# A change to a kernel

A Trainium2 kernel in raw Bass. Each change is traced through the code before it is run; then its result is given, and at the end why.

## The inputs

From the reference program:

~~~python
kernel_name = 'mk_xattn_ffn_d1_seqx_r4_76f07a'
~~~

The reference program's inputs, by name, type and shape:

~~~text
x: float32 [4, 1024, 256]
ctx_1024: float32 [4, 77, 256]
L0_xattn_Wq: float32 [256, 256]
L0_xattn_bq: float32 [256]
L0_xattn_Wk: float32 [256, 16]
L0_xattn_bk: float32 [16]
L0_xattn_Wv: float32 [256, 16]
L0_xattn_bv: float32 [16]
L0_xattn_Wo: float32 [256, 256]
L0_xattn_bo: float32 [256]
L0_ffn_W1: float32 [256, 1024]
L0_ffn_b1: float32 [1024]
L0_ffn_W2: float32 [1024, 256]
L0_ffn_b2: float32 [256]
~~~

## The kernel

This version passes the check below. Parts that the changes do not touch are left out, as marked.

~~~python
import concourse.bass as bass
from concourse import mybir
from contextlib import ExitStack
F32 = mybir.dt.float32
F32R = mybir.dt.float32r
ALU = mybir.AluOpType
ACT = mybir.ActivationFunctionType
AX = mybir.AxisListType
P = 128
NB, SEQ, D = 4, 1024, 256
KEYS = 77
HEADS, DH = 16, 16
FF = 1024
BLK = 512
NT = BLK // P
NBLK = NB * SEQ // BLK
BLK_PER_B = SEQ // BLK
KC = D // P
FC = FF // P
HH = P // DH
HALVES = HEADS // HH
GH = HH // 2
SROW = HH * KEYS
GROUPS = HEADS // GH
GD = GH * DH
GROW = GH * KEYS
PC = -(-SROW // P)
PW = PC * P
PAIRS = 3
UNITS = HALVES * NT
# ... lines 31 to 36 stand in the diff
    out_blk = out.rearrange("b (c t p) d -> (b c) p t d", t=NT, p=P)
    stack = ExitStack()
    def sb(name, shape, dt=F32):
        return stack.enter_context(nc.sbuf_tensor(name, shape, dt))
    def sem(name):
        return stack.enter_context(nc.semaphore(name))
    def f(ap):
        return ap.bitcast(F32)
    with stack:
        ident = sb("ident", [P, P])
        wq = sb("wq", [P, 2, KC, D], F32R)
        wo = sb("wo", [P, 2, KC, D], F32R)
        w1 = sb("w1", [P, 2, KC, FF], F32R)
        w2 = sb("w2", [P, 2, FC, D], F32R)
        bq_sb = sb("bq_sb", [GD, GROUPS])
        b1_sb = sb("b1_sb", [P, FC])
        bk_sb = sb("bk_sb", [P, 1])
        bo_bc = sb("bo_bc", [P, D])
        b2_bc = sb("b2_bc", [P, D])
        bv_bc = sb("bv_bc", [KEYS, DH])
        eps_sb = sb("eps_sb", [P, 1])
        k_rep = sb("k_rep", [P, 2, NB * KEYS])
        v_rows = sb("v_rows", [P, PC, 2, NB, DH])
        p_mask = sb("p_mask", [P, HH])
        k_mask = sb("k_mask", [P, GH])
        v_mask = sb("v_mask", [P, 2, PAIRS, GH])
        k_cur = sb("k_cur", [P, 2, GH, KEYS], F32R)
        v_cur = sb("v_cur", [P, 2, PAIRS, 2, P], F32R)
        x_sb = sb("x_sb", [P, NT, D])
        xb = sb("xb", [P, NT, D])
        xn = sb("xn", [P, NT, D])
        xnT = sb("xnT", [P, 2, KC, BLK], F32R)
        qT = sb("qT", [P, GROUPS, BLK], F32R)
        s_sub = sb("s_sub", [P, 2, PW])
        e_f = sb("e_f", [P, 2, PW])
        pT = sb("pT", [P, 2, HALVES, PC, BLK], F32R)
        att = sb("att", [P, HALVES, BLK])
        attT = sb("attT", [P, 2, HALVES, BLK], F32R)
        smax = sb("smax", [P, 2, HH])
        x2 = sb("x2", [P, NT, D])
        x2b = sb("x2b", [P, NT, D])
        xn2 = sb("xn2", [P, NT, D])
        x2nT = sb("x2nT", [P, 2, KC, BLK], F32R)
        h_f = sb("h_f", [P, 2, BLK])
        st = [sb(f"st{n}", [P, NT, 6]) for n in (1, 2)]
        mv = [sb(f"mv{n}", [P, NT, 2]) for n in (1, 2)]
        nmean = [sb(f"nmean{n}", [P, NT]) for n in (1, 2)]
        lnv = [sb(f"lnv{n}", [P, NT]) for n in (1, 2)]
        rstd = [sb(f"rstd{n}", [P, NT]) for n in (1, 2)]
        y2 = [sb(f"y2_{n}", [P, NT]) for n in (1, 2)]
        vy2 = [sb(f"vy2_{n}", [P, NT]) for n in (1, 2)]
        corr = [sb(f"corr{n}", [P, NT]) for n in (1, 2)]
        istd = [sb(f"istd{n}", [P, NT]) for n in (1, 2)]
        with ExitStack() as early:
            def tmp(name, shape):
                return early.enter_context(nc.sbuf_tensor(name, shape, F32))
            w1_raw = tmp("w1_raw", [P, KC, FF])
            w2_raw = tmp("w2_raw", [P, FC, D])
            wo_raw = tmp("wo_raw", [P, KC, D])
            wq_raw = tmp("wq_raw", [P, KC, D])
            ctx_sb = tmp("ctx_sb", [KEYS, NB, D])
            ctxT = tmp("ctxT", [P, KC, NB * KEYS])
            wk_raw = tmp("wk_raw", [P, KC, DH])
            wk_rep = tmp("wk_rep", [P, KC, HH, DH])
            wv_sb = tmp("wv_sb", [P, KC, DH])
            v_f = tmp("v_f", [KEYS, NB, DH])
            v_all = tmp("v_all", [KEYS, 2, NB, DH])
        hT = sb("hT", [P, 2, FC, BLK], F32R)
        sel = x2b[0:KEYS, :, :].rearrange("k t d -> k (t d)")[:, 0:PW]
        s_ps = stack.enter_context(nc.psum_tensor("s_ps", [P, 4, 512], F32))
        t_ps = stack.enter_context(nc.psum_tensor("t_ps", [P, 2, 512], F32))
        g_ps = stack.enter_context(nc.psum_tensor("g_ps", [P, 2, 512], F32))
        t_flat = t_ps[:, :, :].rearrange("p a b -> p (a b)")
        kv_loaded, wk_loaded = sem("kv_loaded"), sem("wk_loaded")
        kv_bias_loaded, bias_loaded, ffn_bias_loaded = sem("kv_bias_loaded"), sem("bias_loaded"), sem("ffn_bias_loaded")
        wq_loaded, wo_loaded = sem("wq_loaded"), sem("wo_loaded")
# ... lines 113 to 119 stand in the diff
        lnv_done = [sem(f"lnv{n}_done") for n in (1, 2)]
        rstd_done = [sem(f"rstd{n}_done") for n in (1, 2)]
        refined = [sem(f"refined{n}") for n in (1, 2)]
        xn_done, xn2_done = sem("xn_done"), sem("xn2_done")
        xb_done, x2b_done = sem("xb_done"), sem("x2b_done")
        xnT_ps, xnT_hi, xnT_lo = sem("xnT_ps"), sem("xnT_hi"), sem("xnT_lo")
# ... lines 126 to 137 stand in the diff
                      w1[:, LO, c, h * 512:(h + 1) * 512], w1_loaded) for c in range(KC) for h in range(2)]
        w2_pieces = [(w2_raw[:, c:c + 2, :], w2[:, HI, c:c + 2, :], w2[:, LO, c:c + 2, :], w2_loaded)
                     for c in range(0, FC, 2)]
        pieces = w1_pieces + w2_pieces
        assert len(pieces) == UNITS
# ... lines 143 to 148 stand in the diff
            eng.dma_start(wq_raw[:, :, :], Wq.rearrange("(c p) n -> p c n", p=P)).then_inc(wq_loaded, 16)
            for h in range(HH):
                eng.dma_start(bk_sb[h * DH:(h + 1) * DH, :], bk.rearrange("(d a) -> d a", a=1)).then_inc(kv_bias_loaded, 16)
            eng.dma_start(bv_bc[:, :], bv.partition_broadcast(KEYS)).then_inc(kv_bias_loaded, 16)
            eng.dma_start(bq_sb[:, :], bq.rearrange("(g p) -> p g", p=GD), allow_slow_non_contiguous=True).then_inc(bias_loaded, 16)
            eng.dma_start(bo_bc[:, :], bo.partition_broadcast(P)).then_inc(bias_loaded, 16)
            eng.dma_start(wo_raw[:, :, :], Wo.rearrange("(c p) n -> p c n", p=P)).then_inc(wo_loaded, 16)
            eng.dma_start(w1_raw[:, :, :], W1.rearrange("(c p) n -> p c n", p=P)).then_inc(w1_loaded, 16)
            eng.dma_start(w2_raw[:, :, :], W2.rearrange("(c p) n -> p c n", p=P)).then_inc(w2_loaded, 16)
            eng.dma_start(b1_sb[:, :], b1.rearrange("(m p) -> p m", p=P), allow_slow_non_contiguous=True).then_inc(ffn_bias_loaded, 16)
            eng.dma_start(b2_bc[:, :], b2.partition_broadcast(P)).then_inc(ffn_bias_loaded, 16)
# ... lines 160 to 167 stand in the diff
            load_next(0)
            load_next(1)
            store(0)
            with eng.Fori(2, NBLK - 1) as i:
# ... lines 172 to 179 stand in the diff
                n = len(steps) * len(PASSES)
                j = 0
                for s in steps:
                    for a, b in PASSES:
# ... lines 184 to 195 stand in the diff
                        lambda b, c: xnT[:, b, c, :], range(KC)).then_inc(q_ps, 1)
            def scores(u):
                hf, t = divmod(u, NT)
                for j in range(2):
                    for a in (HI, LO):
                        last = nc.tensor.matmul(s_ps[:, 2 * (u % 2) + j, 0:GROW],
                                                qT[:, 2 * hf + j, t * P:(t + 1) * P],
                                                k_cur[:, a, :, :].rearrange("p h k -> p (h k)"),
                                                start=(a == HI), stop=(a == LO))
                last.then_inc(score_ps, 1)
# ... lines 206 to 226 stand in the diff
                    eng.wait_ge(sub_done, 8 * i + k + 1)
                    if k >= 1:
                        eng.wait_ge(e_done, 8 * i + k)
                    for c in range(PC):
                        last = nc.tensor.transpose(t_flat[:, c * P:(c + 1) * P],
                                                   s_sub[:, k % 2, c * P:(c + 1) * P], ident[:, :])
                    last.then_inc(subT_ps, 1)
                    if k + 2 < UNITS:
                        scores(k + 2)
                eng.wait_ge(v_ready, i + 1)
# ... lines 237 to 251 stand in the diff
                    eng.wait_ge(xnT_lo, 2 * (i + 2))
                eng.wait_ge(att_lo, 2 * (i + 1))
                for tp in range(2):
                    for t in (2 * tp, 2 * tp + 1):
                        last = mm3(t_ps[:, tp, (t % 2) * D:(t % 2 + 1) * D],
                                   lambda a, c: attT[:, a, c, t * P:(t + 1) * P],
                                   lambda b, c: wo[:, b, c, :], range(KC))
                    last.then_inc(o_ps, 1)
# ... lines 260 to 282 stand in the diff
            last.then_inc(setup_pe, 1)
            for b in range(NB):
                for c in range(KC):
                    last = nc.tensor.matmul(s_ps[0:KEYS, 3, b * DH:(b + 1) * DH],
# ... lines 287 to 298 stand in the diff
                                        sel[:, c * P:(c + 1) * P],
                                        v_all[:, :, :, :].rearrange("k a b d -> k (a b d)"),
                                        start=True, stop=True)
            last.then_inc(setup_pe, 1)
            eng.wait_ge(q_lo, GROUPS)
            eng.wait_ge(k_ready, 1)
# ... lines 305 to 321 stand in the diff
            eng.dma_start(wk_raw[:, :, :], Wk.rearrange("(c p) n -> p c n", p=P)).then_inc(wk_loaded, 16)
            eng.dma_start(wv_sb[:, :, :], Wv.rearrange("(c p) n -> p c n", p=P)).then_inc(wk_loaded, 16)
            eng.preload_act_table_set("natural_log_exp_and_others")
            def inv_std(n, i):
                eng.wait_ge(nmean_done[n], i + 1)
                nc.scalar.activation(lnv[n][:, :], mv[n][:, :, 1], ACT.Ln, bias=eps_sb[:, :]).then_inc(lnv_done[n], 1)
                eng.wait_ge(lnv_done[n], i + 1)
                nc.scalar.activation(rstd[n][:, :], lnv[n][:, :], ACT.Exp, scale=-0.5).then_inc(rstd_done[n], 1)
            def rows_high(dst, ps_done, done, i):
                for c in range(KC):
                    eng.wait_ge(ps_done, 2 * i + c + 1)
                    nc.scalar.activation(dst[:, HI, c, :], t_ps[:, c, :], ACT.Copy).then_inc(done, 1)
            def query_high(i, m):
                eng.wait_ge(q_ps, 2 * i + m + 1)
                for j in range(2):
                    nc.scalar.activation(qT[0:GD, 2 * m + j, :], s_ps[j * GD:(j + 1) * GD, m, :], ACT.Identity,
# ... lines 338 to 345 stand in the diff
                                     bias=b1_sb[:, k:k + 1]).then_inc(hf_done, 1)
            def step(i, ffn, more):
                for k in range(UNITS):
                    if ffn:
                        hidden(i - 1, k)
                    hf, t = divmod(k, NT)
                    eng.wait_ge(subT_ps, 8 * i + k + 1)
                    src = t_flat[:, 0:PW].rearrange("p (c t) -> p c t", t=P)
# ... lines 354 to 360 stand in the diff
                        raw, high, _, loaded = pieces[k]
                        eng.wait_ge(loaded, 16)
                        nc.scalar.activation(high, raw, ACT.Copy).then_inc(w_hi, 1)
                if more:
                    inv_std(0, i + 1)
                for g in range(4):
                    num, den = group_part(g)
                    hf = g // 2
                    eng.wait_ge(pv_ps, 4 * i + g + 1)
                    nc.scalar.activation(att[num, hf, :], s_ps[den, g, :], ACT.Ln).then_inc(log_done, 1)
                    eng.wait_ge(log_done, 4 * i + g + 1)
                    nc.scalar.activation(att[num, hf, :], att[num, hf, :], ACT.Exp, scale=-1.0).then_inc(inv_done, 1)
                    if g == 2:
                        att_high(i, 0)
                if more:
                    rows_high(xnT, xnT_ps, xnT_hi, i + 1)
                att_high(i, 1)
                if more:
                    query_high(i + 1, 0)
                    inv_std(1, i)
                    query_high(i + 1, 1)
                else:
                    inv_std(1, i)
                rows_high(x2nT, x2nT_ps, x2nT_hi, i)
            def att_high(i, hf):
                eng.wait_ge(att_done, 4 * i + 2 * hf + 2)
# ... lines 387 to 393 stand in the diff
            nc.scalar.activation(k_rep[:, HI, :].bitcast(F32R), s_ps[:, 2, 0:NB * KEYS], ACT.Identity,
                                 bias=bk_sb[:, :]).then_inc(setup_act, 1)
            eng.wait_ge(wq_loaded, 16)
            nc.scalar.activation(wq[:, HI, :, :], wq_raw[:, :, :], ACT.Copy).then_inc(w_hi, 1)
            rows_high(xnT, xnT_ps, xnT_hi, 0)
            eng.wait_ge(wo_loaded, 16)
            nc.scalar.activation(wo[:, HI, :, :], wo_raw[:, :, :], ACT.Copy).then_inc(w_hi, 1)
# ... lines 401 to 403 left out
            step(0, False, True)
            eng.wait_ge(ffn_bias_loaded, 32)
            step(1, True, True)
            with eng.Fori(2, NBLK - 1) as i:
                step(i, True, True)
            step(NBLK - 1, True, False)
            for k in range(FC):
                hidden(NBLK - 1, k)
        @block.vector
        def _(eng):
            def stats(n, src, i, tiles):
                for t in tiles:
                    nc.vector.bn_stats(st[n][:, t, :], src[:, t, :]).then_inc(stats_done[n], 1)
            def moments(n, i):
                for t in range(NT):
                    nc.vector.bn_aggr(mv[n][:, t, :], st[n][:, t, :]).then_inc(aggr_done[n], 1)
                eng.wait_ge(aggr_done[n], 4 * (i + 1))
                nc.vector.tensor_scalar(nmean[n][:, :], mv[n][:, :, 0], -1.0, None, ALU.mult).then_inc(nmean_done[n], 1)
            def normed(n, dst, src, done, i):
                eng.wait_ge(rstd_done[n], i + 1)
                nc.vector.tensor_tensor(y2[n][:, :], rstd[n][:, :], rstd[n][:, :], ALU.mult).then_inc(refined[n], 1)
                eng.wait_ge(refined[n], 4 * i + 1)
                nc.vector.scalar_tensor_tensor(vy2[n][:, :], mv[n][:, :, 1], EPS, y2[n][:, :],
                                               ALU.add, ALU.mult).then_inc(refined[n], 1)
                eng.wait_ge(refined[n], 4 * i + 2)
                nc.vector.tensor_scalar(corr[n][:, :], vy2[n][:, :], -0.5, 1.5, ALU.mult, ALU.add).then_inc(refined[n], 1)
                eng.wait_ge(refined[n], 4 * i + 3)
                nc.vector.tensor_tensor(istd[n][:, :], rstd[n][:, :], corr[n][:, :], ALU.mult).then_inc(refined[n], 1)
                eng.wait_ge(refined[n], 4 * i + 4)
                for t in range(NT):
                    nc.vector.tensor_scalar(dst[:, t, :], src[:, t, :], nmean[n][:, t:t + 1],
                                            istd[n][:, t:t + 1], ALU.add, ALU.mult).then_inc(done, 1)
            def rows_low(dst, high_done, done, i):
                for c in range(KC):
                    eng.wait_ge(high_done, 2 * i + c + 1)
                    nc.vector.tensor_tensor(dst[:, LO, c, :], t_ps[:, c, :], f(dst[:, HI, c, :]),
                                            ALU.subtract).then_inc(done, 1)
            def query_low(i, m):
                for j in range(2):
                    g = 2 * m + j
                    eng.wait_ge(q_hi, GROUPS * i + g + 1)
                    nc.vector.scalar_tensor_tensor(qT[GD:P, g, :], s_ps[j * GD:(j + 1) * GD, m, :],
# ... lines 446 to 451 stand in the diff
                                        e_f[:, k % 2, :].rearrange("p (c t) -> p c t", t=P),
                                        f(pT[:, HI, hf, :, t * P:(t + 1) * P]), ALU.subtract).then_inc(p_lo, 1)
            def att_low(i, hf):
                eng.wait_ge(att_hi, 2 * i + hf + 1)
# ... lines 456 to 476 stand in the diff
                        eng.wait_ge(subT_ps, 8 * i + k - 1)
                    eng.wait_ge(max_done, 8 * i + k + 1)
# ... lines 479 to 496 stand in the diff
                    num, _ = group_part(g)
                    eng.wait_ge(inv_done, 4 * i + g + 1)
                    nc.vector.tensor_tensor(att[num, g // 2, :], s_ps[num, g, :], att[num, g // 2, :],
                                            ALU.mult).then_inc(att_done, 1)
                    if g == 2:
                        att_low(i, 0)
                if more:
# ... lines 504 to 534 stand in the diff
            moments(0, 0)
            normed(0, xn, x_sb, xn_done, 0)
            eng.wait_ge(kv_bias_loaded, 16 * (HH + 1))
# ... lines 538 to 546 stand in the diff
            nc.vector.scalar_tensor_tensor(k_rep[:, LO, :].bitcast(F32R), s_ps[:, 2, 0:NB * KEYS], bk_sb[:, :],
                                           k_rep[:, HI, :], ALU.add, ALU.subtract).then_inc(setup_dve, 1)
            eng.wait_ge(w_hi, 1)
            nc.vector.tensor_tensor(wq[:, LO, :, :], wq_raw[:, :, :], f(wq[:, HI, :, :]),
                                    ALU.subtract).then_inc(w_lo, 1)
            rows_low(xnT, xnT_hi, xnT_lo, 0)
            eng.wait_ge(w_hi, 2)
            nc.vector.tensor_tensor(wo[:, LO, :, :], wo_raw[:, :, :], f(wo[:, HI, :, :]),
                                    ALU.subtract).then_inc(w_lo, 1)
            eng.wait_ge(bias_loaded, 32)
            query_low(0, 0)
            query_low(0, 1)
            eng.wait_ge(setup_pe, 4)
            nc.vector.tensor_copy(v_rows[:, 0:4, :, :, :].rearrange("p c a b d -> p (c a b d)"),
# ... lines 561 to 573 stand in the diff
                return nc.gpsimd.tensor_tensor(dst[:, :, :], src[:, :, :],
                                               row[:, :].unsqueeze(1).broadcast_to([P, NT, D]), ALU.add)
            def keys(i):
                b = i // BLK_PER_B
                for a in (HI, LO):
                    last = nc.gpsimd.tensor_tensor(
                        k_cur[:, a, :, :], k_rep[:, a, bass.ds(b * KEYS, KEYS)].unsqueeze(1).broadcast_to([P, GH, KEYS]),
                        k_mask[:, :].unsqueeze(2).broadcast_to([P, GH, KEYS]), ALU.mult)
                last.then_inc(k_ready, 1)
            def values(i):
                b = i // BLK_PER_B
                for gg in range(2):
                    num, _ = group_part(gg)
                    for a in (HI, LO):
                        last = nc.gpsimd.tensor_tensor(
                            v_cur[:, gg, :, a, num].rearrange("p j (h d) -> p j h d", d=DH),
                            v_rows[:, 2 * gg:2 * gg + PAIRS, a, bass.ds(b, 1), :].broadcast_to([P, PAIRS, GH, DH]),
                            v_mask[:, gg, :, :].unsqueeze(3).broadcast_to([P, PAIRS, GH, DH]), ALU.mult)
# ... lines 592 to 609 stand in the diff
                    eng.wait_ge(pv_ps, 4 * (i + 1))
                    values(i + 1)
# ... lines 612 to 617 stand in the diff
                                    base=0, pattern=[[-1, P]], channel_multiplier=1).then_inc(setup_pool, 1)
            nc.gpsimd.memset(sel[:, SROW:PW], 0.0)
# ... lines 620 to 625 stand in the diff
            nc.gpsimd.affine_select(out=p_mask[:, :], in_=p_mask[:, :], compare_op=ALU.is_ge, fill=0.0,
                                    base=0, pattern=[[-DH, HH]], channel_multiplier=1).then_inc(setup_pool, 1)
            row = [[2 * P - GROW, 2], [P, PAIRS], [-KEYS, GH]]
            nc.gpsimd.affine_select(out=v_mask[:, :, :, :], in_=v_mask[:, :, :, :], compare_op=ALU.is_ge, fill=0.0,
                                    base=0, pattern=row, channel_multiplier=1).then_inc(setup_pool, 1)
            eng.wait_ge(setup_pool, 6)
            nc.gpsimd.affine_select(out=p_mask[:, :], in_=p_mask[:, :], compare_op=ALU.is_ge, fill=0.0,
                                    base=DH - 1, pattern=[[DH, HH]], channel_multiplier=-1).then_inc(setup_pool, 1)
# ... lines 634 to 637 left out
            nc.gpsimd.tensor_tensor(k_mask[:, :], p_mask[:, 0:GH], p_mask[:, GH:HH], ALU.add).then_inc(setup_pool, 1)
            for gg in range(2):
                _, den = group_part(gg)
                for a in (HI, LO):
                    dst = v_cur[:, gg, :, a, den].rearrange("p j (h d) -> p j h d", d=DH)
# ... lines 643 to 654 stand in the diff
            step(1, True, True, False)
# ... lines 656 to 665 stand in the diff
    import numpy as _np
    import concourse.bacc as _bacc
    from concourse import mybir as _mybir
    from concourse.bass_utils import run_bass_kernel_spmd as _run
    nc = _bacc.Bacc("TRN2", target_bir_lowering=False, num_devices=1)
# ... lines 671 to 675 left out
    out = nc.dram_tensor("out_dram", (NB, SEQ, D), F32, kind="ExternalOutput").ap()
# ... lines 677 to 679 left out
~~~

## The check

Each version is built for the chip and then run in the instruction-level simulator with its race detector on. The run must end, and the outputs must be finite and agree with the reference within bounds. A version can fail by a data race, a semaphore race, a deadlock, NaN or inf, wrong values, a read of memory that it has not written, or a refusal by the build. The simulator fills memory that was never written with NaN and refuses most reads of bytes that still belong to an earlier tile.

## Change 1, to the kernel above

~~~diff
--- before.py
+++ after.py
@@ -31,6 +31,10 @@
 SCALE = float(DH) ** -0.5
 EPS = 1e-5
 HI, LO = 0, 1
+POOL_UNITS = (1, 3, 5)
+STAT_UNITS = (1, 3, 5, 6)
+POOL_HIDDEN = (3, 6)
+WARM = (9, 5, 6)
 PASSES = ((HI, HI), (LO, HI), (HI, LO))
 def xattn_ffn(nc, x, ctx, Wq, bq, Wk, bk, Wv, bv, Wo, bo, W1, b1, W2, b2, out):
     x_blk = x.rearrange("b (c t p) d -> (b c) p t d", t=NT, p=P)
@@ -113,7 +117,8 @@
         w1_loaded, w2_loaded = sem("w1_loaded"), sem("w2_loaded")
         x_loaded, out_stored = sem("x_loaded"), sem("out_stored")
         setup_pool, setup_dve, setup_act, setup_pe = (sem(f"setup_{e}") for e in ("pool", "dve", "act", "pe"))
-        w_hi, w_lo = sem("w_hi"), sem("w_lo")
+        wk_repeated = sem("wk_repeated")
+        w_hi, w_lo, w_lo_pool = sem("w_hi"), sem("w_lo"), sem("w_lo_pool")
         stats_done = [sem(f"stats{n}_done") for n in (1, 2)]
         aggr_done = [sem(f"aggr{n}_done") for n in (1, 2)]
         nmean_done = [sem(f"nmean{n}_done") for n in (1, 2)]
@@ -126,12 +131,14 @@
         q_ps, q_hi, q_lo = sem("q_ps"), sem("q_hi"), sem("q_lo")
         k_ready, v_ready = sem("k_ready"), sem("v_ready")
         score_ps, max_done, sub_done = sem("score_ps"), sem("max_done"), sem("sub_done")
-        subT_ps, p_hi, e_done, p_lo = sem("subT_ps"), sem("p_hi"), sem("e_done"), sem("p_lo")
+        subT_ps, p_hi, e_done = sem("subT_ps"), sem("p_hi"), sem("e_done")
+        p_lo, p_lo_pool = sem("p_lo"), sem("p_lo_pool")
         pv_ps, log_done, inv_done, att_done = sem("pv_ps"), sem("log_done"), sem("inv_done"), sem("att_done")
         att_hi, att_lo = sem("att_hi"), sem("att_lo")
         o_ps, x2_done = sem("o_ps"), sem("x2_done")
         x2nT_ps, x2nT_hi, x2nT_lo = sem("x2nT_ps"), sem("x2nT_hi"), sem("x2nT_lo")
         h_ps, h_hi, hf_done, h_lo = sem("h_ps"), sem("h_hi"), sem("hf_done"), sem("h_lo")
+        h_hi_pool = sem("h_hi_pool")
         y_ps, out_done = sem("y_ps"), sem("out_done")
         block = stack.enter_context(nc.Block())
         w1_pieces = [(w1_raw[:, c, h * 512:(h + 1) * 512], w1[:, HI, c, h * 512:(h + 1) * 512],
@@ -143,6 +150,11 @@
         def group_part(g):
             a = (g % 2) * 64
             return slice(a, a + 64), slice(64 - a, 128 - a)
+        def prob_low_done(i, k):
+            before = [u for u in POOL_UNITS if u < k]
+            if k in POOL_UNITS:
+                return p_lo_pool, len(POOL_UNITS) * i + len(before) + 1
+            return p_lo, (UNITS - len(POOL_UNITS)) * i + k - len(before) + 1
         @block.sync
         def _(eng):
             eng.dma_start(x_sb[:, :, :], x_blk[0]).then_inc(x_loaded, 16)
@@ -160,8 +172,8 @@
             def load_next(i):
                 eng.wait_ge(xb_done, i + 1)
                 eng.dma_start(x_sb[:, :, :], x_blk[i + 1]).then_inc(x_loaded, 16)
-            def store(i):
-                for tp in range(2):
+            def store(i, pairs=range(2)):
+                for tp in pairs:
                     eng.wait_ge(out_done, 2 * i + tp + 1)
                     eng.dma_start(out_blk[i][:, 2 * tp:2 * tp + 2, :],
                                   x2b[:, 2 * tp:2 * tp + 2, :]).then_inc(out_stored, 16)
@@ -172,8 +184,11 @@
                 load_next(i)
                 store(i - 1)
             store(NBLK - 2)
-            store(NBLK - 1)
-            eng.wait_ge(out_stored, 32 * NBLK)
+            store(NBLK - 1, [0])
+            for t in range(2, NT):
+                eng.wait_ge(out_done, 2 * (NBLK - 1) + t)
+                eng.dma_start(out_blk[NBLK - 1][:, t, :], x2b[:, t, :]).then_inc(out_stored, 16)
+            eng.wait_ge(out_stored, 32 * NBLK + 16)
         @block.tensor
         def _(eng):
             def mm3(o, lhs, rhs, steps):
@@ -184,12 +199,14 @@
                         last = nc.tensor.matmul(o, lhs(a, s), rhs(b, s), start=(j == 0), stop=(j == n - 1))
                         j += 1
                 return last
-            def transpose_rows(src, done):
-                for c in range(KC):
-                    for t in range(NT):
-                        last = nc.tensor.transpose(t_ps[:, c, t * P:(t + 1) * P],
-                                                   src[:, t, c * P:(c + 1) * P], ident[:, :])
-                    last.then_inc(done, 1)
+            def transpose_rows(src, src_done, done, i):
+                for t in range(NT):
+                    eng.wait_ge(src_done, 4 * i + t + 1)
+                    for c in range(KC):
+                        tr = nc.tensor.transpose(t_ps[:, c, t * P:(t + 1) * P],
+                                                 src[:, t, c * P:(c + 1) * P], ident[:, :])
+                        if t == NT - 1:
+                            tr.then_inc(done, 1)
             def queries():
                 for m in range(KC):
                     mm3(s_ps[:, m, :], lambda a, c: wq[:, a, c, m * P:(m + 1) * P],
@@ -206,21 +223,22 @@
             def ffn_in(k):
                 mm3(g_ps[:, k % 2, :], lambda a, c: w1[:, a, c, k * P:(k + 1) * P],
                     lambda b, c: x2nT[:, b, c, :], range(KC)).then_inc(h_ps, 1)
-            def ffn_out(tp, ps=g_ps, waits=None):
-                def hidden_rows(a, k, t):
-                    if waits is not None and t == 2 * tp and a == HI:
+            def ffn_out(t, ps=g_ps, waits=None):
+                def hidden_rows(a, k):
+                    if waits is not None and a == HI:
                         eng.wait_ge(h_lo, waits + k + 1)
                     return hT[:, a, k, t * P:(t + 1) * P]
-                for t in (2 * tp, 2 * tp + 1):
-                    last = mm3(ps[:, tp, (t % 2) * D:(t % 2 + 1) * D],
-                               lambda a, k: hidden_rows(a, k, t),
-                               lambda b, k: w2[:, b, k, :], range(FC))
-                last.then_inc(y_ps, 1)
-            def step(i, ffn, more):
+                mm3(ps[:, t // 2, (t % 2) * D:(t % 2 + 1) * D], hidden_rows,
+                    lambda b, k: w2[:, b, k, :], range(FC)).then_inc(y_ps, 1)
+            def step(i, ffn, more, ffn_before=True):
                 if ffn:
                     eng.wait_ge(x2nT_lo, 2 * i)
+                    if not ffn_before:
+                        eng.wait_ge(w_lo_pool, len(pieces))
                 for k in range(UNITS):
                     if ffn:
+                        if k == 1 and ffn_before:
+                            eng.wait_ge(out_done, 2 * (i - 1))
                         if k >= 2:
                             eng.wait_ge(hf_done, 8 * (i - 1) + k - 1)
                         ffn_in(k)
@@ -237,15 +255,17 @@
                 for g in range(4):
                     hf, gg = divmod(g, 2)
                     if gg == 0:
-                        eng.wait_ge(p_lo, 8 * i + NT * (hf + 1))
+                        for last_unit in (max(u for u in range(NT * (hf + 1)) if (u in POOL_UNITS) == pool)
+                                          for pool in (False, True)):
+                            eng.wait_ge(*prob_low_done(i, last_unit))
                     mm3(s_ps[:, g, :], lambda a, j: v_cur[:, gg, j, a, :],
                         lambda b, j: pT[:, b, hf, 2 * gg + j, :], range(PAIRS)).then_inc(pv_ps, 1)
                 if more:
-                    eng.wait_ge(xn_done, 4 * (i + 2))
-                    transpose_rows(xn, xnT_ps)
+                    transpose_rows(xn, xn_done, xnT_ps, i + 1)
                 if ffn:
                     eng.wait_ge(h_lo, 8 * i)
                     ffn_out(0)
+                    ffn_out(1)
                 if not ffn:
                     eng.wait_ge(w_lo, 2)
                 if more:
@@ -260,23 +280,31 @@
                 if more:
                     queries()
                 if ffn:
-                    ffn_out(1)
-                eng.wait_ge(xn2_done, 4 * (i + 1))
-                transpose_rows(xn2, x2nT_ps)
+                    ffn_out(2)
+                transpose_rows(xn2, xn2_done, x2nT_ps, i)
                 if more:
                     eng.wait_ge(q_lo, GROUPS * (i + 2))
                     eng.wait_ge(k_ready, i + 2)
                     scores(0)
+                if ffn:
+                    ffn_out(3)
+                if more:
                     scores(1)
+            def keep_warm(n):
+                for _ in range(n):
+                    nc.tensor.matmul(g_ps[:, 1, 0:P], ident[:, :], ident[:, :], start=True, stop=True)
             eng.wait_ge(setup_pool, 2)
+            keep_warm(WARM[0])
             eng.wait_ge(kv_loaded, 16)
             for c in range(KC):
                 for b in range(NB):
                     last = nc.tensor.transpose(s_ps[:, c, b * KEYS:(b + 1) * KEYS],
                                                ctx_sb[:, b, c * P:(c + 1) * P], ident[0:KEYS, 0:KEYS])
             last.then_inc(setup_pe, 1)
+            keep_warm(WARM[1])
             eng.wait_ge(setup_act, 1)
-            eng.wait_ge(setup_dve, 2)
+            eng.wait_ge(setup_dve, 1)
+            eng.wait_ge(wk_repeated, 1)
             for c in range(KC):
                 last = nc.tensor.matmul(s_ps[:, 2, 0:NB * KEYS], wk_rep[:, c, :, :].rearrange("p h d -> p (h d)"),
                                         ctxT[:, c, :], start=(c == 0), stop=(c == KC - 1))
@@ -287,12 +315,12 @@
                                             ctxT[:, c, b * KEYS:(b + 1) * KEYS], wv_sb[:, c, :],
                                             start=(c == 0), stop=(c == KC - 1))
             last.then_inc(setup_pe, 1)
-            eng.wait_ge(xn_done, 4)
-            transpose_rows(xn, xnT_ps)
+            transpose_rows(xn, xn_done, xnT_ps, 0)
+            keep_warm(WARM[2])
             eng.wait_ge(xnT_lo, 2)
             eng.wait_ge(w_lo, 1)
             queries()
-            eng.wait_ge(setup_dve, 5)
+            eng.wait_ge(setup_dve, 4)
             eng.wait_ge(setup_pool, 4)
             for c in range(PC):
                 last = nc.tensor.matmul(g_ps[:, c // 4, (c % 4) * P:(c % 4 + 1) * P],
@@ -305,17 +333,20 @@
             scores(0)
             scores(1)
             step(0, False, True)
-            step(1, True, True)
+            step(1, True, True, False)
             with eng.Fori(2, NBLK - 1) as i:
                 step(i, True, True)
             step(NBLK - 1, True, False)
             eng.wait_ge(x2nT_lo, 2 * NBLK)
             for k in range(FC):
+                if k == 1:
+                    eng.wait_ge(out_done, 2 * (NBLK - 1))
                 if k >= 2:
                     eng.wait_ge(hf_done, 8 * (NBLK - 1) + k - 1)
                 ffn_in(k)
             ffn_out(0, t_ps, 8 * (NBLK - 1))
-            ffn_out(1, t_ps)
+            for t in range(1, NT):
+                ffn_out(t, t_ps)
         @block.scalar
         def _(eng):
             eng.dma_start(ctx_sb[:, :, :], ctx.rearrange("b k d -> k b d")).then_inc(kv_loaded, 16)
@@ -338,8 +369,9 @@
                                          bias=bq_sb[:, 2 * m + j:2 * m + j + 1]).then_inc(q_hi, 1)
             def hidden(i, k):
                 eng.wait_ge(h_ps, 8 * i + k + 1)
-                nc.scalar.activation(hT[:, HI, k, :], g_ps[:, k % 2, :], ACT.Relu,
-                                     bias=b1_sb[:, k:k + 1]).then_inc(h_hi, 1)
+                if k not in POOL_HIDDEN:
+                    nc.scalar.activation(hT[:, HI, k, :], g_ps[:, k % 2, :], ACT.Relu,
+                                         bias=b1_sb[:, k:k + 1]).then_inc(h_hi, 1)
                 if k >= 2:
                     eng.wait_ge(h_lo, 8 * i + k - 1)
                 nc.scalar.activation(h_f[:, k % 2, :], g_ps[:, k % 2, :], ACT.Relu,
@@ -354,7 +386,7 @@
                     nc.scalar.activation(pT[:, HI, hf, :, t * P:(t + 1) * P], src, ACT.Exp,
                                          scale=SCALE).then_inc(p_hi, 1)
                     if k >= 2:
-                        eng.wait_ge(p_lo, 8 * i + k - 1)
+                        eng.wait_ge(*prob_low_done(i, k - 2))
                     nc.scalar.activation(e_f[:, k % 2, :], t_flat[:, 0:PW], ACT.Exp,
                                          scale=SCALE).then_inc(e_done, 1)
                     if not ffn:
@@ -387,7 +419,7 @@
                 nc.scalar.activation(attT[:, HI, hf, :], att[:, hf, :], ACT.Copy).then_inc(att_hi, 1)
             eng.wait_ge(setup_pe, 1)
             nc.scalar.activation(ctxT[:, :, :], s_ps[:, 0:KC, 0:NB * KEYS], ACT.Copy).then_inc(setup_act, 1)
-            eng.wait_ge(setup_dve, 2)
+            eng.wait_ge(setup_dve, 1)
             inv_std(0, 0)
             eng.wait_ge(kv_bias_loaded, 16 * (HH + 1))
             eng.wait_ge(setup_pe, 2)
@@ -446,6 +478,8 @@
                                                    bq_sb[:, g:g + 1], f(qT[0:GD, g, :]),
                                                    ALU.add, ALU.subtract).then_inc(q_lo, 1)
             def prob_low(i, k):
+                if k in POOL_UNITS:
+                    return
                 hf, t = divmod(k, NT)
                 eng.wait_ge(e_done, 8 * i + k + 1)
                 nc.vector.tensor_tensor(pT[:, LO, hf, :, t * P:(t + 1) * P],
@@ -456,21 +490,17 @@
                 nc.vector.tensor_tensor(attT[:, LO, hf, :], att[:, hf, :], f(attT[:, HI, hf, :]),
                                         ALU.subtract).then_inc(att_lo, 1)
             def result(i, tp, ps=g_ps):
-                eng.wait_ge(y_ps, 2 * i + tp + 1)
+                eng.wait_ge(y_ps, 4 * i + 2 * tp + 2)
                 nc.vector.tensor_tensor(x2b[:, 2 * tp:2 * tp + 2, :],
                                         ps[:, tp, :].rearrange("p (t d) -> p t d", d=D),
                                         x2b[:, 2 * tp:2 * tp + 2, :], ALU.add).then_inc(out_done, 1)
-            def weight_low(k):
-                raw, high, low, _ = pieces[k]
-                eng.wait_ge(w_hi, 2 + k + 1)
-                nc.vector.tensor_tensor(low, raw, f(high), ALU.subtract).then_inc(w_lo, 1)
-            def step(i, ffn, more):
+            def step(i, ffn, more, ffn_before):
                 for k in range(UNITS):
                     eng.wait_ge(score_ps, 8 * i + k + 1)
                     s = s_ps[:, 2 * (k % 2):2 * (k % 2) + 2, 0:GROW].rearrange("p j (h k) -> p j h k", k=KEYS)
                     m = smax[:, k % 2, :].rearrange("p (j h) -> p j h", j=2)
                     nc.vector.tensor_reduce(m, s, AX.X, ALU.max).then_inc(max_done, 1)
-                    if more and k == 6:
+                    if more and k == 7:
                         eng.wait_ge(stats_done[0], 4 * (i + 2))
                     if k >= 2:
                         prob_low(i, k - 2)
@@ -479,18 +509,16 @@
                     nc.vector.tensor_tensor(s_sub[:, k % 2, 0:SROW].rearrange("p (j h k) -> p j h k", j=2, k=KEYS),
                                             s, m.unsqueeze(3).broadcast_to([P, 2, GH, KEYS]),
                                             ALU.subtract).then_inc(sub_done, 1)
-                    if more and 2 <= k < 2 + NT:
-                        if k == 2:
+                    if more and k in STAT_UNITS:
+                        if k == STAT_UNITS[0]:
                             eng.wait_ge(x_loaded, 16 * (i + 2))
-                        stats(0, x_sb, i + 1, [k - 2])
-                    if more and k == 6:
+                        stats(0, x_sb, i + 1, [STAT_UNITS.index(k)])
+                    if more and k == 7:
                         moments(0, i + 1)
-                    if not ffn and k >= 1:
-                        weight_low(k - 1)
+                    if ffn_before and k == 0:
+                        result(i - 2, 1)
                 prob_low(i, UNITS - 2)
                 prob_low(i, UNITS - 1)
-                if not ffn:
-                    weight_low(UNITS - 1)
                 if more:
                     normed(0, xn, x_sb, xn_done, i + 1)
                 for g in range(4):
@@ -504,31 +532,25 @@
                     rows_low(xnT, xnT_hi, xnT_lo, i + 1)
                 att_low(i, 1)
                 if ffn:
+                    eng.wait_ge(x2b_done, i)
                     result(i - 1, 0)
-                    eng.wait_ge(x2b_done, i)
                 for tp in range(2):
                     eng.wait_ge(o_ps, 2 * i + tp + 1)
                     nc.vector.tensor_tensor(x2[:, 2 * tp:2 * tp + 2, :],
                                             t_ps[:, tp, :].rearrange("p (t d) -> p t d", d=D),
                                             xb[:, 2 * tp:2 * tp + 2, :], ALU.add).then_inc(x2_done, 1)
-                for tp in range(2):
                     eng.wait_ge(x2_done, 2 * i + tp + 1)
                     stats(1, x2, i, (2 * tp, 2 * tp + 1))
                 eng.wait_ge(stats_done[1], 4 * (i + 1))
+                moments(1, i)
                 if more:
                     query_low(i + 1, 0)
-                moments(1, i)
+                normed(1, xn2, x2, xn2_done, i)
                 if more:
                     query_low(i + 1, 1)
-                normed(1, xn2, x2, xn2_done, i)
-                if ffn:
-                    result(i - 1, 1)
                 rows_low(x2nT, x2nT_hi, x2nT_lo, i)
             nc.vector.memset(eps_sb[:, :], EPS)
             nc.vector.memset(s_sub[:, :, SROW:PW], 0.0).then_inc(setup_dve, 1)
-            eng.wait_ge(wk_loaded, 32)
-            nc.vector.tensor_copy(wk_rep[:, :, :, :],
-                                  wk_raw[:, :, :].unsqueeze(2).broadcast_to([P, KC, HH, DH])).then_inc(setup_dve, 1)
             eng.wait_ge(x_loaded, 16)
             stats(0, x_sb, 0, range(NT))
             eng.wait_ge(stats_done[0], 4)
@@ -538,9 +560,9 @@
             eng.wait_ge(setup_pe, 3)
             nc.vector.tensor_tensor(v_f[:, :, :], s_ps[0:KEYS, 3, 0:NB * DH].rearrange("k (b d) -> k b d", d=DH),
                                     bv_bc[:, :].unsqueeze(1).broadcast_to([KEYS, NB, DH]), ALU.add).then_inc(setup_dve, 1)
+            eng.wait_ge(setup_dve, 2)
+            nc.vector.tensor_copy(v_all[:, HI, :, :].bitcast(F32R), v_f[:, :, :]).then_inc(setup_dve, 1)
             eng.wait_ge(setup_dve, 3)
-            nc.vector.tensor_copy(v_all[:, HI, :, :].bitcast(F32R), v_f[:, :, :]).then_inc(setup_dve, 1)
-            eng.wait_ge(setup_dve, 4)
             nc.vector.tensor_tensor(v_all[:, LO, :, :].bitcast(F32R), v_f[:, :, :], v_all[:, HI, :, :],
                                     ALU.subtract).then_inc(setup_dve, 1)
             eng.wait_ge(setup_act, 2)
@@ -561,13 +583,18 @@
                                   g_ps[:, 0, :])
             nc.vector.tensor_copy(v_rows[:, 4, :, :, :].rearrange("p a b d -> p (a b d)"),
                                   g_ps[:, 1, 0:P]).then_inc(setup_dve, 1)
-            step(0, False, True)
-            step(1, True, True)
+            step(0, False, True, False)
+            step(1, True, True, False)
             with eng.Fori(2, NBLK - 1) as i:
-                step(i, True, True)
-            step(NBLK - 1, True, False)
+                step(i, True, True, True)
+            step(NBLK - 1, True, False, True)
+            result(NBLK - 2, 1)
+            eng.wait_ge(x2b_done, NBLK)
             result(NBLK - 1, 0, t_ps)
-            result(NBLK - 1, 1, t_ps)
+            for t in range(2, NT):
+                eng.wait_ge(y_ps, 4 * (NBLK - 1) + t + 1)
+                nc.vector.tensor_tensor(x2b[:, t, :], t_ps[:, 1, (t - 2) * D:(t - 1) * D], x2b[:, t, :],
+                                        ALU.add).then_inc(out_done, 1)
         @block.gpsimd
         def _(eng):
             def plus_row(dst, src, row):
@@ -592,18 +619,36 @@
                 last.then_inc(v_ready, 1)
             def hidden_low(i, k):
                 eng.wait_ge(hf_done, 8 * i + k + 1)
+                if k in POOL_HIDDEN:
+                    nc.gpsimd.tensor_copy(hT[:, HI, k, :], h_f[:, k % 2, :]).then_inc(h_hi_pool, 1)
+                    eng.wait_ge(h_hi_pool, len(POOL_HIDDEN) * i + POOL_HIDDEN.index(k) + 1)
                 nc.gpsimd.tensor_tensor(hT[:, LO, k, :], h_f[:, k % 2, :], f(hT[:, HI, k, :]),
                                         ALU.subtract).then_inc(h_lo, 1)
+            def prob_low(i, k):
+                hf, t = divmod(k, NT)
+                eng.wait_ge(e_done, 8 * i + k + 1)
+                nc.gpsimd.tensor_tensor(pT[:, LO, hf, :, t * P:(t + 1) * P],
+                                        e_f[:, k % 2, :].rearrange("p (c t) -> p c t", t=P),
+                                        f(pT[:, HI, hf, :, t * P:(t + 1) * P]), ALU.subtract).then_inc(p_lo_pool, 1)
             def x2_plus_bias(i):
                 eng.wait_ge(x2_done, 2 * (i + 1))
                 plus_row(x2b, x2, b2_bc).then_inc(x2b_done, 1)
+            def weight_low(k):
+                raw, high, low, _ = pieces[k]
+                eng.wait_ge(w_hi, 2 + k + 1)
+                nc.gpsimd.tensor_tensor(low, raw, f(high), ALU.subtract).then_inc(w_lo_pool, 1)
             def step(i, ffn, more, stored):
+                for k in range(UNITS):
+                    if ffn:
+                        hidden_low(i - 1, k)
+                    if k in POOL_UNITS:
+                        prob_low(i, k)
+                    if not ffn and k < len(w1_pieces):
+                        weight_low(k)
                 if ffn:
                     if stored:
                         eng.wait_ge(out_stored, 32 * (i - 1))
                     x2_plus_bias(i - 1)
-                    for k in range(FC):
-                        hidden_low(i - 1, k)
                 if more:
                     eng.wait_ge(score_ps, 8 * (i + 1))
                     keys(i + 1)
@@ -612,6 +657,9 @@
                     eng.wait_ge(x2_done, 2 * (i + 1))
                     eng.wait_ge(xn_done, 4 * (i + 2))
                     plus_row(xb, x_sb, bo_bc).then_inc(xb_done, 1)
+                if not ffn:
+                    for k in range(len(w1_pieces), len(pieces)):
+                        weight_low(k)
             nc.gpsimd.memset(ident[:, :], 0.0).then_inc(setup_pool, 1)
             eng.wait_ge(setup_pool, 1)
             nc.gpsimd.affine_select(out=ident[:, :], in_=ident[:, :], compare_op=ALU.not_equal, fill=1.0,
@@ -620,6 +668,9 @@
             eng.wait_ge(setup_pool, 2)
             nc.gpsimd.tensor_copy(sel[:, 0:SROW].rearrange("k (h j) -> k h j", j=KEYS),
                                   ident[0:KEYS, 0:KEYS].unsqueeze(1).broadcast_to([KEYS, HH, KEYS])).then_inc(setup_pool, 1)
+            eng.wait_ge(wk_loaded, 32)
+            nc.gpsimd.tensor_copy(wk_rep[:, :, :, :],
+                                  wk_raw[:, :, :].unsqueeze(2).broadcast_to([P, KC, HH, DH])).then_inc(wk_repeated, 1)
             nc.gpsimd.memset(p_mask[:, :], 1.0)
             nc.gpsimd.memset(v_mask[:, :, :, :], 1.0).then_inc(setup_pool, 1)
             eng.wait_ge(setup_pool, 4)
@@ -643,12 +694,12 @@
                     mask = v_mask[:, gg, :, :].unsqueeze(3).broadcast_to([P, PAIRS, GH, DH])
                     nc.gpsimd.tensor_scalar(dst, mask, 1.0 if a == HI else 0.0, 0.0, ALU.mult, ALU.add)
             eng.wait_ge(setup_pool, 9)
-            eng.wait_ge(setup_dve, 6)
+            eng.wait_ge(setup_dve, 5)
             keys(0)
             eng.wait_ge(bias_loaded, 32)
             eng.wait_ge(x_loaded, 16)
             plus_row(xb, x_sb, bo_bc).then_inc(xb_done, 1)
-            eng.wait_ge(setup_dve, 7)
+            eng.wait_ge(setup_dve, 6)
             values(0)
             step(0, False, True, False)
             eng.wait_ge(ffn_bias_loaded, 32)
@@ -656,10 +707,10 @@
             with eng.Fori(2, NBLK - 1) as i:
                 step(i, True, True, True)
             step(NBLK - 1, True, False, True)
+            for k in range(FC):
+                hidden_low(NBLK - 1, k)
             eng.wait_ge(out_stored, 32 * (NBLK - 1))
             x2_plus_bias(NBLK - 1)
-            for k in range(FC):
-                hidden_low(NBLK - 1, k)
 _INS = ["x", "ctx_1024", "L0_xattn_Wq", "L0_xattn_bq", "L0_xattn_Wk", "L0_xattn_bk", "L0_xattn_Wv",
         "L0_xattn_bv", "L0_xattn_Wo", "L0_xattn_bo", "L0_ffn_W1", "L0_ffn_b1", "L0_ffn_W2", "L0_ffn_b2"]
 def kernel(**inputs):
~~~

### Trace

1. Hunks in order.
- New constants `POOL_UNITS`, `STAT_UNITS`, `POOL_HIDDEN`, `WARM`.
- New semaphores `wk_repeated`, `w_lo_pool`, `p_lo_pool`, `h_hi_pool`; helper `prob_low_done`.
- Sync: the last block is stored as pair 0, then tiles 2 and 3; the final wait is `32*NBLK+16`.
- PE: per-tile `transpose_rows`; per-tile `ffn_out` (4 `y_ps` per block); waits on `w_lo_pool` and `out_done`; `keep_warm` into `g_ps[:,1,0:P]`; `setup_dve` renumbered.
- ACT: skips the `hT` HI write for k in (3, 6); `prob_low_done` waits.
- DVE: `prob_low` skips units 1, 3, 5; `result(i-2,1)` moves to k=0; stats, moments and `query_low` are reordered; `weight_low` and the `wk_rep` copy are removed.
- Pool: gains the `hT` HI copy, `prob_low`, `weight_low` and the `wk_rep` copy; `x2_plus_bias` moves after the unit loop.

2. Setup counts. DVE `setup_dve` is now: memset 1, `v_f` 2, `v_all` HI 3, LO 4, `k_rep` LO 5, `v_rows` 6. PE waits 4, Pool waits 5 and 6, DVE waits 2 and 3, each one below the old value. ACT waits 1 (old 2), and the memset of `eps_sb` sits before increment 1 in both versions. PE also reads `wv_sb`, formerly ordered through the DVE's `wk_loaded` wait. Pool now waits `wk_loaded, 32` before raising `wk_repeated`, which PE waits for, so `wv_sb` is covered. The DVE wait on `wk_loaded` was the only wait removed with that block.

3. `keep_warm`. It reads `ident` after `setup_pool, 2`, is a single start/stop fp32 group, and writes bank `g_ps[:,1]`. The next write there is the `sel` matmul with c=4 and `start=True`, and the Trainium skill page "TensorE: Matmul & The Clock Gate" states that matmuls start and end in program order. No other engine touches that bank earlier.

4. `prob_low_done`. DVE units 0, 2, 4, 6, 7 give 5 per block: k=0→5i+1, 2→5i+2, 4→5i+3, 6→5i+4, 7→5i+5. Pool units 1, 3, 5 give 3i+1..3i+3. PE for hf=0 waits on units 2 (`p_lo` 5i+2) and 3 (`p_lo_pool` 3i+2); for hf=1 on units 7 (5i+5) and 5 (3i+3). ACT waits for unit k-2 before rewriting `e_f[:,k%2]`. For k=0, 1 of block i+1, the earlier readers are units 6 and 7, which PE awaited before `pv_ps`, and ACT waited on `pv_ps`. Pool's `prob_low` has SBUF operands only and uses the same `e_done` wait as the DVE form.

5. Weights. `w_lo` now gets only wq (1) and wo (2), matching PE's waits. Pool does pieces 0..3 in the loop and 4..7 at the end of step 0, total 8 = `len(pieces)`, awaited in PE step 1. ACT's `w_hi` at unit k needs only the loads, so Pool's `w_hi, 2+k+1` is met. `hT` reuses the bytes of the raw weights. Its first write follows `h_ps` 1, which follows `w_lo_pool` 8.

6. Bank `g_ps[:,1]`. It holds tiles 2 and 3 of block i-2, written in PE step i-1 and read by `result(i-2,1)` at DVE step i, k=0, after `y_ps` 4(i-2)+4. `out_done` order is result(0,0)=1, (0,1)=2, (1,0)=3, so result(j,tp)=2j+tp+1. PE at k=1 waits `2*(i-1)`, which is result(i-2,1). For i=2 that is 2. In the tail, `2*(NBLK-1)`=14 is result(6,1), issued right after DVE step 7. Is there a cycle? DVE k=0 needs `score_ps` 8i+1 and `ffn_out(3)`, both issued in PE step i-1, so none. Bank 0: `ffn_in(0)` of step i follows `x2nT_lo, 2i`, raised after result(i-2,0) on DVE, whose x2 adds feed that chain.

7. `x2b` hand-over. Pool step i waits `out_stored` 32(i-1), the stores of block i-2. Those need `out_done` 2(i-2)+2, given at DVE step i k=0. Sync order for i=2 is `load_next(1)` (needs `xb_done` 2, Pool step 0), then `store(0)`. `Fori(2)` has `load_next(2)` (needs `xb_done` 3, end of Pool step 1), then `store(1)`, needed by Pool step 3. All are earlier. `result(i-1,0)` now waits `x2b_done, i` first, and the x2 overwrite follows it, so Pool's read of `x2` is protected. `result(i-2,1)` comes after the same wait in step i-1. Could store increments mix at `out_stored` 32(i-1)? Block i-1's stores need `x2b_done` i, which comes after that wait, so no.

8. Tail. PE writes `t_ps` bank 0 (tiles 0, 1), then bank 1 (tile 2 in columns 0:256, tile 3 in 256:512), raising `y_ps` 29..32. `result(7,0,t_ps)` waits 30 and reads bank 0 while PE writes bank 1; these are different banks. The new loop at t=2 waits `y_ps` 28+2+1=31 and reads `t_ps[:,1,0:256]`. PE issues `ffn_out(3,t_ps)` with `waits=None`, so with no wait at all: 24 matmuls into `t_ps[:,1,256:512]` start straight after tile 2's last matmul. Does anything hold them apart from the DVE read? No line does: DVE waits only for 31, and PE does not wait on `out_done`. Both cover all 128 partitions of one 2 KiB bank. The Trainium skill page "PSUM — Partial Sum Buffer" states that two engines on one bank and quadrant collide even at disjoint columns, raising an error and returning wrong data. The old code read this bank only after both tiles were complete. This pair is unordered on every schedule.

9. Tail counts. `out_done`: result(7,0)=15, t=2→16, t=3→17. Sync waits 15, then 14+2=16 and 17. Stores are 7×32+3×16=272=32×8+16. These agree.

10. Pool `hidden_low` for k=3, 6. It copies `h_f` into `hT` HI after `hf_done`, then waits on `h_hi_pool` 2i+1 or 2i+2 before the subtract. That wait is what the Trainium skill page "GPSIMD Engine Reference" asks for between dependent Pool instructions. PE reads HI after `h_lo`. The earlier PE read of `hT[:,HI,k]` precedes `ffn_in(k)` in matmul order, and that precedes `hf_done`. A float32r output from a Pool `tensor_copy` is new; Pool already writes float32r with `tensor_tensor`, and on the copy form the Trainium skill does not say.

11. `transpose_rows`. Both increments come at t=3, with c=0 then c=1. ACT reads bank 0 after the first while PE writes bank 1, with no further writes to bank 0. The first `xn2_done` wait follows the x2 adds that read `t_ps`. For `xn`, the transposes follow the pv waits, with ACT's reads of `t_flat` done via `p_lo` of unit 7.

12. DVE reorder. The `stats_done[0]` wait at k=7 for 4(i+2) follows stats at k=1, 3, 5, 6. `query_low(i+1,1)` after `normed`: PE transposes `xn2` before waiting on `q_lo`, and ACT runs `inv_std(1,i)` before `query_high(i+1,1)`, so there is no cycle.

13. Weighing. Counts and wait chains close, and no deadlock appears. One fault stands on the printed lines: in the last block the DVE read of `t_ps[:,1,0:D]` runs unordered against the matmuls of `ffn_out(3,t_ps)` in the same bank. The Pool float32r copy is a lesser, unproven risk at build. The forecast is a PSUM bank conflict reported as a data race.

Verdict before the run: it fails with a data race (chance of passing: 22 in 100).

### Result

The version failed with a data race.

~~~text
PsumBankConflict: PSUM bank conflict (core 0): DVE READ(t_ps) and the earlier PE WRITE(t_ps) both use PSUM bank 5, partitions 0-31, and nothing orders them: the earlier instruction is PE instruction #2470 and engine DVE is only synchronized with PE instructions through #2451.
Prior Instruction I-1654 :  PE Matmult out=[dt.float32@t_ps_set+768:[[1024, 128], [1, 256]]] in=[dt.float32r@w2_set+1536:[[4096, 128], [1, 256]], dt.float32r@hT_set+3456:[[8192, 128], [1, 128]]] start_tensor_calc=False stop_tensor_calc=False tile_size=(128, 128) tile_position=(0, 0) 
Current Instruction I-2822 : DVE TensorTensor wait:S[y_ps]>=31 out=[dt.float32@x2b_set+512:[[1024, 128], [1, 256]]] in=[dt.float32@t_ps_set+512:[[1024, 128], [1, 256]], dt.float32@x2b_set+512:[[1024, 128], [1, 256]]] op=AluOpType.add  update:S[out_done]++1
~~~

## Trying a fix

Step 8 of the trace found this fault: the DVE instruction waiting `S[y_ps]>=31` reads `t_ps_set+512`, tile 2, while PE instruction #2470 writes `t_ps_set+768`, tile 3, both in PSUM bank 5. Tile 3 needs another bank; `g_ps[:, 1]` is free by then, and tile 2 still finishes early.

~~~diff
--- before.py
+++ after.py
@@ -347,5 +347,5 @@
             ffn_out(0, t_ps, 8 * (NBLK - 1))
             for t in range(1, NT):
-                ffn_out(t, t_ps)
+                ffn_out(t, g_ps if t == NT - 1 else t_ps)
         @block.scalar
         def _(eng):
@@ -594,5 +594,6 @@
             for t in range(2, NT):
                 eng.wait_ge(y_ps, 4 * (NBLK - 1) + t + 1)
-                nc.vector.tensor_tensor(x2b[:, t, :], t_ps[:, 1, (t - 2) * D:(t - 1) * D], x2b[:, t, :],
+                ps = g_ps if t == NT - 1 else t_ps
+                nc.vector.tensor_tensor(x2b[:, t, :], ps[:, 1, (t - 2) * D:(t - 1) * D], x2b[:, t, :],
                                         ALU.add).then_inc(out_done, 1)
         @block.gpsimd
~~~

Tile 3 now writes and is read in `g_ps[:, 1]`, so the read of tile 2 shares no bank with it. Before that write, PE has waited for `out_done` 14, which covers `result(NBLK - 2, 1)`, and for `h_lo` 64, which follows ACT's last reads of `g_ps`. No count changes. The remaining risk is a second fault that the first one hid in this late part of the run, or wrong values, since the comparison had not yet been reached. Chance of passing: 88 in 100.

The patched version passed the check.

The run confirms the cure in the simulator; it was not run on a chip. Tile 3 goes to `g_ps[:, 1, D:2 * D]`, so the early read of tile 2 shares no bank with a running matmul. The patch adds no wait and gives up no part of the change: tile 2 can still be added and stored while tile 3 is computed. Another bank is not strictly needed, as the try says: a read of tile 2 that waits for `y_ps` 32 would also be ordered, but tile 2 would then have to wait for tile 3. The pass also covers the comparison of values. The printed lines show no other place to mend.

## Why change 1 failed

The rule is the one that step 8 cites from the Trainium skill: two engines may not use one PSUM bank and quadrant at once, even at disjoint columns. Before the change, `y_ps` rose only after both tiles of a bank were done, and `result` keeps that order with `4 * i + 2 * tp + 2`. On trn2 an overlap raises `PSUM_COLLISION` and the reader mostly gets wrong data, so a run of the failing version on a chip would go wrong whenever the two accesses overlap in time (not run).

The trace in hindsight. Step 8 decided it, with the right pair, bank halves and wait value 31.

Step 5 is false in "ACT's `w_hi` at unit k needs only the loads". ACT first waits for `subT_ps` 8i+k+1 and, for k≥2, for `prob_low_done(i, k - 2)`, which is Pool's `p_lo_pool` at k=3, 5 and 7. Pool issues `prob_low(i, k)` before `weight_low(k)`, so no cycle forms and the conclusion holds. Step 5's reuse of the raw weight bytes by `hT` was inferred from the allocation order.

Step 10 is too broad where it says what the GPSIMD page asks for between dependent Pool instructions. The page asks for a wait where the second instruction reads partitions that a different Q7 core wrote. Here the copy and the subtract use the same partitions from the same start, so each core reads what it wrote itself.

The first result settles the build doubt of steps 10 and 13: the Pool float32r `tensor_copy` was accepted. The patched version keeps that copy, and its outputs agreed with the reference within bounds.

To carry over. When a matmul completion signal is split from one per PSUM bank to one per tile, check for each early reader whether TensorE is still writing another tile into the same bank and quadrant. Disjoint columns do not separate them.
